# A change to a kernel

A Trainium2 kernel in raw Bass. Each change is traced through the code before it is run; then its result is given, and at the end why.

## The inputs

From the reference program:

~~~python
kernel_name = 'mk_xattn_ffn_d2_seqx_r8_7f0c51'
~~~

The reference program's inputs, by name, type and shape:

~~~text
x: float32 [32, 128, 128]
ctx_1024: float32 [32, 77, 128]
mask_1x1xSxS2_ik0: int32 [1, 1, 128, 77]
L0_xattn_wq: float32 [1024, 128]
L0_xattn_wk: float32 [256, 128]
L0_xattn_wv: float32 [256, 128]
L0_xattn_wo: float32 [128, 1024]
L0_xattn_q_norm_w: float32 [64]
L0_xattn_k_norm_w: float32 [64]
L0_ffn_wg: float32 [8, 128]
L0_ffn_w1: float32 [8, 256, 128]
L0_ffn_w3: float32 [8, 256, 128]
L0_ffn_w2: float32 [8, 128, 256]
L1_xattn_w_q: float32 [128, 128]
L1_xattn_w_k: float32 [128, 128]
L1_xattn_w_v: float32 [128, 128]
L1_xattn_w_o: float32 [128, 128]
L1_ffn_wqkv: float32 [2, 128, 1536]
L1_ffn_q_scale: float32 [2, 64]
L1_ffn_k_scale: float32 [2, 64]
L1_ffn_wo: float32 [2, 512, 128]
L1_ffn_ln_g: float32 [2, 128]
L1_ffn_ln_b: float32 [2, 128]
L1_ffn_w1: float32 [2, 128, 682]
L1_ffn_b1: float32 [2, 682]
L1_ffn_w2: float32 [2, 341, 128]
L1_ffn_b2: float32 [2, 128]
~~~

## The kernel

This version passes the check below. Parts that the changes do not touch are left out, as marked.

~~~python
from contextlib import ExitStack
import numpy as np
import concourse.bass as bass
from concourse import mybir
F32 = mybir.dt.float32
F32R = mybir.dt.float32r
BF16 = mybir.dt.bfloat16
I32 = mybir.dt.int32
U32 = mybir.dt.uint32
ALU = mybir.AluOpType
ACT = mybir.ActivationFunctionType
AX = mybir.AxisListType
NB = 32
T = 128
D = 128
SK = 77
H0, HK0, DH0 = 16, 4, 64
NE, INTER = 8, 256
NCH = NE * INTER // 128
H1, DH1 = 16, 8
DEPTH, HL, DL = 2, 8, 64
# ... lines 22 to 26 left out
ST = 8
# ... lines 28 to 31 left out
SEG = 2
NBS = NB // SEG
TB = NBS * T // 128
ROOM = NBS * T + 128
NT = TB * 2 + NE
# ... lines 37 to 40 left out
        self.i, self.phase, self.n, self.unroll, self.part = i, phase, n, unroll, part
        self.static = type(i) is int
# ... lines 43 to 53 left out
def pipeline(eng, n, lags, unroll, body, parts=None, between=None, first_step=0, last_step=None):
    assert lags % unroll == 0 and (n - lags) % unroll == 0
    ends = (parts or []) + [n]
    for i in range(first_step, lags):
        body(It(i, i % unroll, n, unroll, 0))
    for part, end in enumerate(ends):
        first = lags if part == 0 else ends[part - 1]
        assert (end - first) % unroll == 0
        if part > 0 and between is not None:
            between(part - 1)
        with eng.Fori(first, end - unroll + 1, unroll) as r:
            for u in range(unroll):
                body(It(r + u, u, n, unroll, part))
    for i in range(n, n + lags if last_step is None else last_step):
        body(It(i, i % unroll, n, unroll, len(ends) - 1))
    if between is not None and last_step is None:
        between(len(ends) - 1)
# ... lines 71 to 78 left out
def program(nc, out, x_in, ctx_in, mask_in, wq0_in, wkv0_in, wo0_in, nrm0_in, wg_in, w1e_in, w3e_in, w2e_in,
            l1_in, wqkv_in, qks_in, wol_in, lng_in, w1l_in, b1l_in, w2l_in,
            ident_in, band_in, rot_in, keyi_in, head_in):
    with ExitStack() as ctx:
# ... lines 83 to 94 left out
        R = [ctx.enter_context(nc.psum_tensor(f"slot{i}", [128, 2, 512], F32)) for i in range(4)]
        def bank(k):
            return R[k // 2][:, k % 2, :]
        X = at("X", [128, NB, D])
# ... lines 99 to 114 left out
        onesb = at("onesb", [128, 128], BF16)
        later = at("later", [128, 128])
        expert = at("expert", [128, NE])
        region = at("region", [128, NE])
        steps = at("steps", [128, NBS])
        order = at("order", [128, NE, NE])
        tile = at("tile", [128, NT])
        r_ = {}
# ... lines 123 to 140 left out
        h_ = {}
# ... lines 142 to 151 left out
        table = {}
# ... lines 153 to 167 left out
        st = at("st", [128, ST, 6])
# ... lines 169 to 260 left out
        d["v1"] = at("d_v1", [128, 4, HL, 65])
# ... lines 262 to 268 left out
        f["gt"] = at("f_gt", [128, 2, 3, 512])
# ... lines 270 to 281 left out
        ys = [nc.dram_tensor(f"answers{h}", (YROWS, D), F32, kind="Internal").ap() for h in range(SEG)]
        made = {}
        def S(name):
            if name not in made:
                made[name] = sem(name)
            return made[name]
        def load(e):
# ... lines 289 to 294 left out
            e.dma_start(X[:, 0:NB // 2, :], x_in[:, 0:half].rearrange("p (b d) -> p b d", d=D)).then_inc(S("x0_in"), 16)
# ... lines 296 to 298 left out
            e.dma_start(X[:, NB // 2:NB, :], x_in[:, half:2 * half].rearrange("p (b d) -> p b d", d=D)).then_inc(S("x1_in"), 16)
# ... lines 300 to 303 left out
            nothing = zero[:].unsqueeze(1).to_broadcast([128, ZROWS // 512, 512])
# ... lines 305 to 326 left out
        def split_expert_dve(e, n):
            e.wait_ge(S("high"), 7 + n + 1)
            e.tensor_tensor(half_of_experts(w13[1], n), staged_experts(n), half_of_experts(w13[0], n).bitcast(F32),
                            ALU.subtract).then_inc(S("split"), 1)
        def split_dve(e):
# ... lines 332 to 338 left out
            for n, ((hi, lo), w) in enumerate(((wq0, 1024), (wkv0, 512))):
                e.wait_ge(S("high"), n + 1)
                e.tensor_tensor(lo[:], stage[:, n, 0:w], hi[:].bitcast(F32), ALU.subtract).then_inc(S("split"), 1)
            e.memset(r_["Ms"][:], 0.0).then_inc(S("r_Ms"), 4)
            first_stats(e, 0)
            e.wait_ge(S("const_in"), 16 * N_CONST)
            e.tensor_scalar(maskb[:], mask[:].unsqueeze(1).to_broadcast([128, 4, SK]), 0.0, BAND, ALU.is_equal, ALU.mult)\
                .then_inc(S("const"), 1)
            e.tensor_tensor(a["wqk"][:], nrm0[:, 0:1], nrm0[:, 1:2], ALU.mult).then_inc(S("const"), 1)
# ... lines 348 to 350 left out
        def first_stats(e, n):
            b = n * ST
            e.wait_ge(S(f"x{2 * b // NB}_in"), 16)
            for u in range(ST):
                e.bn_stats(st[:, u, :], X[:, b + u, :]).then_inc(S("stat0"), 1)
            for u in range(ST):
                e.wait_ge(S("stat0"), b + u + 1)
                e.bn_aggr(agg[:, u, :], st[:, u, :]).then_inc(S("stat"), 1)
            e.wait_ge(S("stat"), b + ST)
            e.tensor_tensor(mv[:, b:b + ST, :], agg[:], eps[:], ALU.add).then_inc(S("var0"), 1)
# ... lines 361 to 365 left out
        def start_pool(e):
            for t, pattern, partition in ((later[:], [[1, 128]], -1), (expert[:], [[1, NE]], 0), (region[:], [[ROOM, NE]], 0),
                                          (steps[:], [[128, NBS]], 0), (order[:], [[1, NE], [-1, NE]], 0), (tile[:], [[1, NT]], 0)):
                e.iota(t, pattern, base=0, channel_multiplier=partition, allow_small_or_imprecise_dtypes=True).then_inc(S("counted"), 1)
            e.memset(onesb[:], 1.0).then_inc(S("counted"), 1)
            e.wait_ge(S("counted"), 7)
            e.tensor_scalar(upper[:], later[:], 0.0, None, ALU.is_gt).then_inc(S("counted"), 1)
            e.tensor_scalar(order[:], order[:], 0.0, None, ALU.is_ge).then_inc(S("counted"), 1)
# ... lines 374 to 378 left out
            e.sem_inc(S("apart"), 1)
        def passes(e, o, ws, xs):
            e.matmul(o, ws[1], xs[0], start=True, stop=False)
            e.matmul(o, ws[0], xs[1], start=False, stop=False)
# ... lines 383 to 388 stand in the diff
            e.wait_ge(S("counted"), 9)
            def router(it):
                b5, b6 = it.b(5), it.b(6)
                if b5 is None and b6 is None:
# ... lines 393 to 395 left out
                if it.static:
                    e.wait_ge(S("ac_add"), it.upto(5))
                if b6 is not None and it.m(6, GB) == 3:
                    e.wait_ge(S("r_v"), count(b6, 4, 4))
                    e.wait_ge(S("r_M"), count(b6))
                    e.wait_ge(S("r_Ms"), count(b6))
                    e.matmul(R[0][:, 0, 160:192], upper[:], r_["M"][:].rearrange("p a b -> p (a b)"), start=True, stop=False)
                    for j in range(GB):
                        for k in range(j):
                            e.matmul(R[0][:, 0, 160 + NE * j:168 + NE * j], onesb[:], r_["M"][:, k, :], start=False, stop=False)
                        mm = e.matmul(R[0][:, 0, 160 + NE * j:168 + NE * j], onesb[:], r_["Ms"][:, half_of(it, 6), :],
                                      start=False, stop=(j == GB - 1))
                    mm.then_inc(S("r_pf"), 4)
                if b5 is not None:
                    e.wait_ge(S("r_v"), count(b5, 1, 4))
                    e.transpose(R[0][:, 0, 0:128], r_["xn"][:, it.m(5, 8), :], ident[:]).then_inc(S("r_p"), 1)
            def logits(it):
                b = it.b(5)
# ... lines 414 to 419 stand in the diff
                    if it.seen(3):
                        e.wait_ge(S("ac_expa"), it.upto(3))
                else:
                    if it.seen(3):
# ... lines 424 to 429 left out
            def values(it, between=None):
                b = it.b(3)
                if b is not None:
                    if it.seen(1):
                        e.wait_ge(S("ac_v"), it.upto(1))
                    if it.static:
# ... lines 436 to 452 left out
            def output(it, routed=True):
                b = it.b(4)
                if b is not None:
                    if it.seen(1):
                        e.wait_ge(S("a_ev"), nth(it.upto(1), 4, 4))
                    if it.static:
                        if it.seen(5):
                            e.wait_ge(S("ac_add"), it.upto(5))
# ... lines 461 to 468 left out
            def body(it):
                b = it.b(2)
                if b is not None:
                    if it.seen(4):
                        e.wait_ge(S("ac_oTe"), it.upto(4))
                    if it.static:
# ... lines 475 to 482 left out
                if b is not None:
                    p = it.m(1, 2)
                    if it.seen(5):
                        e.wait_ge(S("ac_add"), it.upto(5))
                    if it.static:
# ... lines 488 to 508 left out
                if b is not None:
                    e.wait_ge(S("a_qTe"), count(b))
                    e.wait_ge(S("a_kTe"), count(b))
                    for half, slot in ((0, 2), (1, 3)):
# ... lines 513 to 516 left out
                            if it.seen(3):
                                e.wait_ge(S("ac_pTb"), it.upto(3))
                        for k in range(4):
                            c = 4 * half + k
                            mm = e.matmul(R[slot][:, k // 2, 2 * SK * (k % 2):2 * SK * (k % 2) + 2 * SK],
# ... lines 522 to 527 stand in the diff
                        e.wait_ge(S("a_ev"), nth(it.upto(1), 4, 4))
                b = it.b(0)
                if b is not None:
                    e.wait_ge(S("ac_xn"), count(b))
                    e.transpose(R[0][:, 1, 384:512], a["xn"][:, it.m(0, 2), :], ident[:]).then_inc(S("ac_xTp"), 1)
                b = it.b(1)
                if b is not None:
                    e.wait_ge(S("a_k"), count(b, 2, 2))
                    for c in range(4):
# ... lines 537 to 552 stand in the diff
            turned(tail[2], 0)
            output(tail[2], False)
            turned(tail[2], 1)
            values(tail[2])
            for i in range(1, HEAD):
                step(SEG * NT, 8, tiles, i)
                if i == 1:
                    output(tail[3], False)
                if i in (2, 4, 6):
                    e.wait_ge(S("ac_add"), NB)
                    if i > 2:
                        e.wait_ge(S("r_v"), count(NB - 5 + i // 2, 4, 4))
                    router(tail[1 + i // 2])
                if i in (3, 5, 7):
# ... lines 567 to 573 stand in the diff
        def a_scalar(e):
            def body(it):
                b = it.b(2)
                if b is not None:
                    e.wait_ge(S("a_qT"), count(b))
# ... lines 579 to 609 left out
                if it.static and it.i == NB + 2:
# ... lines 611 to 620 left out
                if it.static and 2 <= it.i <= 3:
                    split_expert_act(e, it.i - 2)
            pipeline(e, NB, 8, 4, body, [A_PART], last_step=NB + 2)
            tiles = b_scalar(e)
            step(SEG * NT, 4, tiles, 0)
            step(NB, 4, body, NB + 2)
            for i in range(1, HEAD):
                step(SEG * NT, 4, tiles, i)
# ... lines 629 to 638 left out
        def normalize(e, t, h, nk):
            p = t["p"][:, h, :]
            return e.tensor_tensor(p, p, t["rc"][:, h].unsqueeze(2).to_broadcast([128, h.stop - h.start, nk]), ALU.mult)
        def layernorm(e, src, dst, b, m):
            return e.tensor_scalar(dst[:, m:m + 1, :], rows(src, b), mv[:, bass.ds(b, 1), 0:1].rearrange("p a b -> p (a b)"),
                                   rs[:, bass.ds(b, 1)], ALU.subtract, ALU.mult)
        def a_vector(e):
            e.wait_ge(S("rs"), 1)
            def largest(b, it, half, slot):
                s = R[slot][:, :, 0:4 * SK].rearrange("p a (j k) -> p a j k", k=SK)
                h = slice(8 * half, 8 * half + 8)
                e.wait_ge(S(("ac_Sa", "ac_Sb")[half]), count(b))
                mx = R[slot][:, 0, 4 * SK:4 * SK + 8]
                e.tensor_reduce(mx, s, AX.X, ALU.max, negate=True).then_inc(S(("ac_mxa", "ac_mxb")[half]), 1)
                e.wait_ge(S("a_rq"), count(b))
                e.wait_ge(S(("ac_mxa", "ac_mxb")[half]), count(b))
                e.tensor_tensor(a["nm"][:, h], mx, a["rq"][:, it.m(2, 2), h], ALU.mult)\
# ... lines 656 to 658 left out
            def chosen(b):
                e.wait_ge(S("r_v"), count(b, 4, 4))
                e.tensor_copy(r_["id"][:, bass.ds(b - 3, GB), :], r_["ix"][:, :, 0:2]).then_inc(S("r_g"), 4)
                e.tensor_tensor(r_["dl"][:, bass.ds(b - 3, GB)], r_["mx"][:, :, 1], r_["mx"][:, :, 0], ALU.subtract)\
                    .then_inc(S("r_dl"), 4)
                e.wait_ge(S("r_g"), after_group(b, 1))
                e.tensor_tensor(r_["oh"][:].rearrange("p a b k -> p (a b) k"),
                                r_["id"][:, bass.ds(b - 3, GB), :].rearrange("p a b -> p (a b)").unsqueeze(2).to_broadcast([128, 2 * GB, NE]),
                                expert[:].unsqueeze(1).to_broadcast([128, 2 * GB, NE]), ALU.is_equal).then_inc(S("r_g"), 4)
                e.wait_ge(S("r_g"), after_group(b, 2))
                e.tensor_tensor(r_["M"][:], r_["oh"][:, :, 0, :], r_["oh"][:, :, 1, :], ALU.add).then_inc(S("r_M"), 4)
            def places(b, h, p):
                e.wait_ge(S("r_pf"), count(b))
                e.tensor_tensor(r_["pf"][:], R[0][:, 0, 160:192].rearrange("p (a b) -> p a b", b=NE),
                                region[:].unsqueeze(1).to_broadcast([128, GB, NE]), ALU.add).then_inc(S("r_ps"), 4)
                e.tensor_reduce(r_["red"][:], r_["M"][:].rearrange("p a b -> p b a"), AX.X, ALU.add).then_inc(S("r_g"), 4)
                e.wait_ge(S("r_ps"), count(b))
                for k in range(2):
                    i = e.tensor_tensor(r_["t"][:, :, k, :], r_["oh"][:, :, k, :], r_["pf"][:], ALU.mult)
                i.then_inc(S("r_g"), 4)
                e.wait_ge(S("r_g"), after_group(b, 3))
                e.tensor_tensor(r_["Ms"][:, h, :], r_["Ms"][:, h, :], r_["red"][:], ALU.add).then_inc(S("r_Ms"), 4)
                e.wait_ge(S("r_g"), after_group(b, 4))
# ... lines 682 to 724 stand in the diff
                flat2 = lambda t: t[:, b, :].rearrange("p a b -> p (a b)")
                e.wait_ge(S("h_dx"), 2 * h + 2)
                e.tensor_tensor(w["eq"][:], flat2(r_["id"]).unsqueeze(2).to_broadcast([128, 2 * NBS, NE]),
                                expert[:].unsqueeze(1).to_broadcast([128, 2 * NBS, NE]), ALU.is_equal).then_inc(S("r_w"), 1)
                e.wait_ge(S("r_w"), 4 * h + 1)
                e.tensor_tensor(w["eq"][:], w["eq"][:], w["dx"][:, h, :].unsqueeze(1).to_broadcast([128, 2 * NBS, NE]), ALU.mult)\
                    .then_inc(S("r_w"), 1)
                e.wait_ge(S("r_w"), 4 * h + 2)
                e.tensor_reduce(w["sh"][:], w["eq"][:], AX.X, ALU.add).then_inc(S("r_w"), 1)
                e.wait_ge(S("r_w"), 4 * h + 3)
                e.scalar_tensor_tensor(out=flat2(r_["pos"]), in0=w["sh"][:], scalar=0.0, in1=flat2(r_["pr"]),
                                       op0=ALU.add, op1=ALU.add).then_inc(S("r_w"), 1)
            def sums(b, half):
                h = slice(8 * half, 8 * half + 8)
                e.wait_ge(S(("ac_expa", "ac_expb")[half]), count(b))
                e.tensor_reduce(a["sum"][:, h], a["p"][:, h, :], AX.X, ALU.add).then_inc(S("a_sum"), 1)
                e.wait_ge(S("a_sum"), count(b, 1 + 2 * half, 4))
                e.reciprocal(a["rc"][:, h], a["sum"][:, h]).then_inc(S("a_sum"), 1)
            def row_normed(it):
                b5 = it.b(5)
                if b5 is not None:
# ... lines 746 to 749 left out
                    layernorm(e, X, r_["xn"], b5, it.m(5, 8)).then_inc(S("r_v"), 1)
# ... lines 751 to 778 left out
            def added(it):
                b = it.b(4)
                if b is not None:
                    e.wait_ge(S("ac_wo"), count(b))
                    e.tensor_tensor(rows(X, b), rows(X, b), R[0][:, 0:1, 0:128], ALU.add).then_inc(S("ac_add"), 1)
            def measured(it):
                b = it.b(4)
                if b is not None:
                    e.wait_ge(S("ac_add"), count(b))
                    apart(e)
                    e.bn_stats(st[:, 0, :], rows(X, b)).then_inc(S("ac_bn"), 1)
                    stats_tail(e, b, S("ac_bn"), S("ac_ag"), S("ac_ve"))
            def body(it):
                b = it.b(0)
                if b is not None:
                    layernorm(e, X, a["xn"], b, it.m(0, 2)).then_inc(S("ac_xn"), 1)
                b = it.b(1)
                if b is not None:
                    e.wait_ge(S("a_ev"), count(b, 2, 4))
                    e.tensor_reduce(a["ssk"][0:SK, :], a["sqk"][0:SK, :].rearrange("p (h d) -> p h d", d=DH0),
                                    AX.X, ALU.add).then_inc(S("a_var"), 1)
                    e.wait_ge(S("a_var"), count(b, 1, 4))
                    e.tensor_scalar(a["vvk"][0:SK, :], a["ssk"][0:SK, :], 1.0 / DH0, RMS_EPS, ALU.mult, ALU.add)\
# ... lines 802 to 804 left out
                b = it.b(2)
                if b is not None:
                    largest(b, it, 0, 2)
                row_turned(it)
                b = it.b(2)
# ... lines 810 to 815 stand in the diff
                if b is not None:
                    sums(b, 0)
                b = it.b(0)
                if b is not None:
# ... lines 820 to 824 left out
                    e.tensor_tensor(a["xT"][1][:, it.m(0, 2), :], R[0][:, 1, 384:512],
                                    a["xT"][0][:, it.m(0, 2), :].bitcast(F32), ALU.subtract).then_inc(S("ac_xl"), 1)
                b = it.b(1)
                if b is not None:
                    e.wait_ge(S("a_pj"), count(b, 3, 3))
                    for odd in range(2):
                        o = slice(64 * odd, 64 * odd + 64)
                        i = e.tensor_scalar(a["kb"][o, it.m(1, 2), :, SK * odd:SK * odd + SK],
                                            R[0][o, 1, 0:4 * SK].rearrange("p (g k) -> p g k", k=SK), a["wqk"][o, 0:1], None, ALU.mult)
# ... lines 834 to 836 left out
                if b is not None:
                    e.wait_ge(S("a_ev"), count(b, 1, 4))
                    e.tensor_reduce(a["ssq"][:], a["sq"][:].rearrange("p (h d) -> p h d", d=DH0), AX.X, ALU.add)\
                        .then_inc(S("a_var"), 1)
                b = it.b(1)
                if b is not None:
                    e.wait_ge(S("a_var"), count(b, 3, 4))
                    if past(b - 1):
                        e.wait_ge(S("a_rq"), count(b - 1))
                    e.tensor_scalar(a["vvq"][:], a["ssq"][:], 1.0 / DH0, RMS_EPS, ALU.mult, ALU.add)\
                        .then_inc(S("a_var"), 1)
                b = it.b(2)
# ... lines 849 to 854 stand in the diff
                    if it.i < NB // ST - 1:
# ... lines 856 to 864 stand in the diff
                e.wait_ge(S("r_w"), 9)
# ... lines 866 to 872 stand in the diff
            added(tail[2])
            second_half(tail[2])
            measured(tail[2])
            row_normed(tail[2])
            for i in range(1, HEAD):
                step(SEG * NT, 4, tiles, i)
# ... lines 879 to 884 left out
                    row_chosen(tail[1 + i // 2])
                    if i < 7:
                        row_normed(tail[2 + i // 2])
                if i == 7:
# ... lines 889 to 900 stand in the diff
            e.wait_ge(bn, count(b, j + 1, k, base))
            apart(e)
            e.bn_aggr(agg[:, 0, :], st[:, 0, :]).then_inc(ag, 1)
            e.wait_ge(ag, count(b, j + 1, k, base))
            e.tensor_tensor(rows(mv, b), agg[:, 0:1, :], eps[:, 0:1, :], ALU.add).then_inc(vs, 1)
# ... lines 906 to 909 left out
        def half_of(it, lag):
            if it.static:
                return (it.i - lag) // NBS
            return (A_PART + it.phase - lag) // NBS if it.part else 0
# ... lines 914 to 923 left out
        def a_pool(e):
            e.wait_ge(S("ctx_in"), 16)
            def body(it):
                if it.static and it.i == 7:
                    e.wait_ge(S("cleared0"), 16)
                b = it.b(1)
                if b is not None:
# ... lines 931 to 936 left out
                    e.tensor_tensor(a["kn"][0:SK, :, :, :],
                                    a["kr"][0:SK, :].rearrange("p (h d) -> p h d", d=DH0).unsqueeze(2).to_broadcast([SK, 4, 2, DH0]),
                                    a["rk"][0:SK, :].unsqueeze(2).unsqueeze(3).to_broadcast([SK, 4, 2, DH0]),
                                    ALU.mult).then_inc(S("a_k"), 1)
                if it.static and 1 <= it.i < NB // ST:
# ... lines 942 to 947 left out
                if b is not None:
                    e.wait_ge(S("a_sum"), count(b, 2, 4))
                    normalize(e, a, slice(0, 8), SK).then_inc(S("ac_na"), 1)
                b = it.b(2)
                if b is not None:
                    e.wait_ge(S("a_sum"), count(b, 4, 4))
                    normalize(e, a, slice(8, 16), SK).then_inc(S("ac_nb"), 1)
# ... lines 955 to 967 left out
            pipeline(e, NB, 16, 8, body, [A_PART], cleared)
        def split_context(e, t, it, b):
# ... lines 970 to 975 left out
            e.tensor_tensor(t["c"][1][:, m:m + 1, :], rows(ctx_sb, b), t["c"][0][:, m:m + 1, :].bitcast(F32),
                            ALU.subtract).then_inc(S("ac_cl"), 1)
        LAST = SEG * NT - 1
        def first_batch(it, lag, upto=0):
            return it.static and 0 <= it.i - lag <= upto
        def tile_bank(it):
            return bank(1) if it.static else bank(it.m(0, 2))
        def b_tensor(e):
            t = g_
            expert_of = [e.alloc_register(f"expert_of{j}") for j in range(8)]
            def body(it):
                b = it.b(0)
                if b is not None:
# ... lines 989 to 993 left out
                    elif it.static:
# ... lines 995 to 1000 left out
                if b is not None:
                    q = it.m(1, 2)
                    if it.m(1, 4) == 0:
                        e.load(expert_of[it.m(1, 8):it.m(1, 8) + 4], table["expert"][0:1, bass.ds(b, 4)])
# ... lines 1005 to 1060 left out
        def b_vector(e):
            t = g_
            def body(it):
                b = it.b(0)
                if b is not None:
                    q = it.m(0, 2)
                    e.wait_ge(S("b_xh"), count(b))
                    e.tensor_tensor(t["xT"][1][:, q, :], tile_bank(it)[:, 0:128], t["xT"][0][:, q, :].bitcast(F32), ALU.subtract)\
                        .then_inc(S("b_xl"), 1)
                b = it.b(1)
                if b is not None:
# ... lines 1072 to 1075 left out
                    e.tensor_tensor(t["g"][:, q, :], bank(2 + q)[:, INTER:2 * INTER], t["s"][:, q, :], ALU.mult).then_inc(S("b_g"), 1)
# ... lines 1077 to 1084 left out
        def b_sync(e):
            t = g_
            read_at = [e.alloc_register(f"read_at{j}") for j in range(4)]
            def body(it):
                b = it.b(0)
                if b is not None:
# ... lines 1091 to 1096 left out
                    e.dma_start(t["x"][:, m, :], xs[min(it.part, 1)][bass.ds(k, 128), :]).then_inc(S(f"b_x{m}"), 16)
# ... lines 1098 to 1104 left out
            def routed(h):
                if h < SEG:
                    e.wait_ge(S("r_tab"), 3 * h + 3)
                    for j in range(2 * GB):
                        e.wait_ge(S(f"r_sc{j}"), 16 * (NBS // GB) * (h + 1))
# ... lines 1110 to 1120 left out
        def split_layers_dve(e, n):
            half, cols, (hi, lo), _ = d_weights[n]
            e.wait_ge(S("high"), 9 + n + 1)
            e.tensor_tensor(lo[:], stage[:, half, cols], hi[:].bitcast(F32), ALU.subtract).then_inc(S("split"), 1)
        def c_tensor(e):
            t = c_
            def body(it):
# ... lines 1128 to 1179 left out
                if it.b(5) is not None or it.b(2) is not None or it.b(6) is not None:
# ... lines 1181 to 1184 left out
                    if it.seen(7):
                        e.wait_ge(S("ac_add"), it.upto(7, NB))
# ... lines 1187 to 1210 left out
        def c_scalar(e):
            t = c_
            def body(it):
                if it.static and it.i == 3:
# ... lines 1215 to 1227 left out
                if b is not None:
                    e.wait_ge(S("c_proj"), count(b))
                    e.activation(t["qT"][0][:, it.m(3, 2), :], R[0][:, 0, 0:128], ACT.Copy, scale=float(DH1) ** -0.5)
# ... lines 1231 to 1239 left out
        def c_vector(e):
            t = c_
            e.wait_ge(S("r_w"), 11)
            def largest(b, half, slot):
                s = R[slot][:, :, 0:4 * SK].rearrange("p a (j k) -> p a j k", k=SK)
                e.wait_ge(S(("ac_Sa", "ac_Sb")[half]), count(b, base=NB))
                e.tensor_reduce(t["nm"][:, 8 * half:8 * half + 8], s, AX.X, ALU.max, negate=True)\
                    .then_inc(S(("ac_mxa", "ac_mxb")[half]), 1)
            def body(it):
                b = it.b(2)
                if b is not None:
                    e.wait_ge(S("c_rs"), count(b))
                    layernorm(e, X, t["xn"], b, it.m(2, 2)).then_inc(S("ac_xn"), 1)
# ... lines 1253 to 1257 left out
                if b is not None:
                    m = it.m(1, 4)
                    e.wait_ge(S(f"r_sc{m}"), 8 * (b - m) + 32 + 4 * NB)
                    for k in range(2):
                        if k == 1:
                            e.wait_ge(S("c_mix"), count(b, 1, 2))
                        e.scalar_tensor_tensor(out=rows(X, b), in0=t["yg"][:, m, k:k + 1, :], scalar=r_["w"][:, k, bass.ds(b, 1)],
                                               in1=rows(X, b), op0=ALU.mult, op1=ALU.add).then_inc(S("c_mix"), 1)
                    e.wait_ge(S("c_mix"), count(b, 2, 2))
                    apart(e)
                    e.bn_stats(st[:, 1, :], rows(X, b)).then_inc(S("c_st"), 1)
                    e.wait_ge(S("c_st"), count(b, 1, 3))
                    apart(e)
                    e.bn_aggr(agg[:, 1, :], st[:, 1, :]).then_inc(S("c_st"), 1)
                    e.wait_ge(S("c_st"), count(b, 2, 3))
                    e.tensor_tensor(rows(mv, b), agg[:, 1:2, :], eps[:, 1:2, :], ALU.add).then_inc(S("c_st"), 1)
                b = it.b(3)
                if b is not None:
                    e.wait_ge(S("ac_v"), count(b, base=NB))
                    e.scalar_tensor_tensor(out=t["qT"][1][:, it.m(3, 2), :], in0=R[0][:, 0, 0:128], scalar=float(DH1) ** -0.5,
                                           in1=t["qT"][0][:, it.m(3, 2), :].bitcast(F32), op0=ALU.mult, op1=ALU.subtract)\
                        .then_inc(S("c_sp"), 1)
                    e.tensor_tensor(t["kl"][:], R[0][:, 0, 128:128 + SK], t["kh"][:].bitcast(F32), ALU.subtract)\
                        .then_inc(S("c_sp"), 1)
                    blocks = head[:].unsqueeze(2).to_broadcast([128, 4, SK])
                    e.tensor_tensor(t["kb"][0][:, it.m(3, 2), :, :], t["kh"][:].bitcast(F32).unsqueeze(1).to_broadcast([128, 4, SK]),
                                    blocks, ALU.mult)
                    e.wait_ge(S("c_sp"), count(b, 2, 3))
                    e.tensor_tensor(t["kb"][1][:, it.m(3, 2), :, :], t["kl"][:].unsqueeze(1).to_broadcast([128, 4, SK]),
                                    blocks, ALU.mult).then_inc(S("c_sp"), 1)
# ... lines 1288 to 1294 left out
                if b3 is not None:
# ... lines 1296 to 1298 left out
                    e.tensor_tensor(t["oT"][:, it.m(5, 2), :], R[0][:, 1, 0:128], t["rcT"][:], ALU.mult).then_inc(S("ac_oTe"), 1)
# ... lines 1300 to 1302 left out
                if b4 is not None:
                    e.tensor_tensor(rows(X, b4), rows(X, b4), R[0][:, 1:2, 256:384], ALU.add).then_inc(S("ac_add"), 1)
                if b4 is not None:
                    e.wait_ge(S("ac_add"), count(b4, base=NB))
                    apart(e)
                    e.bn_stats(st[:, 0, :], rows(X, b4)).then_inc(S("ac_bn"), 1)
                    stats_tail(e, b4, S("ac_bn"), S("ac_ag"), S("ac_ve"), base=NB)
                if it.static and it.i in (5, 6):
                    l = it.i - 5
                    e.tensor_tensor(T1[:, l, :, :], rot[:, 0, :, :], qks[:, l, 0, :, :], ALU.mult).then_inc(S("d_con"), 1)
                    e.tensor_tensor(T2[:, l, :, :], rot[:, 1, :, :], qks[:, l, 1, :, :], ALU.mult).then_inc(S("d_con"), 1)
# ... lines 1314 to 1324 stand in the diff
                if part == 0:
                    for m in range(2):
                        e.wait_ge(S(f"b_out{m}"), 16 * SEG * NT // 4)
            def body(it):
                b = it.b(0)
                if b is not None:
# ... lines 1331 to 1337 left out
                    for k in range(2):
                        e.indirect_dma_start(c_["yg"][:, m, k, :], None, ys[it.part][:, :],
# ... lines 1340 to 1355 left out
            return body, [NBS], second_half
# ... lines 1357 to 1366 left out
        def slot_free(e, l, n):
            if l == 0:
                if n == 0:
                    e.wait_ge(S("ac_add"), count(NB - 1, base=NB))
# ... lines 1371 to 1379 left out
        def da_tensor(e, l):
            t, B = d, NB * l
            def body(it):
                if it.static and it.i == 0 and l == 0:
                    e.wait_ge(S("split"), 8)
                    e.wait_ge(S("d_con"), 7)
# ... lines 1386 to 1423 left out
                if b is not None:
# ... lines 1425 to 1427 left out
                    for h in range(HL):
                        o = DL * (h % 2)
                        mm = e.matmul(R[2][:, h % 2, 128 * (h // 2):128 * (h // 2) + 128], t["qT"][o:o + DL, h // 2, :],
                                      t["qT"][o:o + DL, 4 + h // 2, :], start=False, stop=(h >= HL - 2))
# ... lines 1432 to 1443 left out
                if b is not None:
                    e.wait_ge(S("d_pT"), count(b, base=B))
                    for h in range(HL):
                        mm = e.matmul(R[3][:, h // 4, 65 * (h % 4):65 * (h % 4) + 65], t["pT"][:, 4 * (h % 2) + h // 2, :],
                                      t["v1"][:, it.m(5, 4), h, :], start=True, stop=True)
# ... lines 1449 to 1467 left out
        def da_scalar(e, l):
            t, B = d, NB * l
            def body(it):
# ... lines 1471 to 1483 left out
                if b is not None:
# ... lines 1485 to 1487 left out
                    e.activation(t["v1"][:, it.m(2, 4), :, 0:DL], R[1][:, 0, :].rearrange("p (a b) -> p a b", b=DL), ACT.Copy)\
# ... lines 1489 to 1507 left out
        def da_vector(e, l):
            t, B = d, NB * l
            def body(it):
# ... lines 1511 to 1526 left out
                if b is not None and l == 0:
# ... lines 1528 to 1531 left out
                    e.tensor_scalar(rows(Z, b), rows(X, b), mv[:, bass.ds(b, 1), 0:1].rearrange("p a b -> p (a b)"),
                                    rs[:, bass.ds(b, 1)], ALU.subtract, ALU.mult).then_inc(S("d_zn"), 1)
# ... lines 1534 to 1542 left out
                if b is not None:
# ... lines 1544 to 1549 left out
                    e.tensor_tensor(t["nm"][:].rearrange("p (a j) -> p a j", a=2), R[1][:, 0, 0:8].rearrange("p (a j) -> p a j", a=2),
                                    t["r"][:, it.m(4, 4), 0:8].rearrange("p (j a) -> p a j", a=2), ALU.mult).then_inc(S("d_max"), 1)
# ... lines 1552 to 1560 left out
                if b is not None:
# ... lines 1562 to 1566 left out
                    e.tensor_tensor(t["on"][:, it.m(5, 2), :].rearrange("p (a j k) -> p a j k", a=2, j=4), o[:, :, :, 0:64],
                                    rc.unsqueeze(3).to_broadcast([128, 2, 4, 64]), ALU.mult).then_inc(S("d_div"), 1)
                b = it.b(7)
                if b is not None:
# ... lines 1571 to 1573 left out
                    e.bn_stats(st[:, 0, :], rows(H2, b)).then_inc(S("ac_bn"), 1)
                    stats_tail(e, b, S("ac_bn"), S("ac_ag"), S("ac_ve"), base=B + 2 * NB)
                b = it.b(6)
                if b is not None:
                    e.wait_ge(S("d_wo"), count(b, base=B))
                    e.tensor_tensor(rows(Z, b), rows(Z, b), R[1][:, 1:2, 0:128], ALU.add).then_inc(S("d_add"), 1)
            return body
        def da_pool(e, l):
            t, B = d, NB * l
            def body(it):
                b = it.b(2)
                if b is not None:
                    p = it.m(2, 2)
                    e.wait_ge(S("d_rot"), count(b, 1, 3, base=B))
                    e.tensor_tensor(t["A"][:, p, :], t["A"][:, p, :], t["B"][:, p, :], ALU.add).then_inc(S("d_key"), 1)
# ... lines 1589 to 1601 left out
        def da_sync(e, l):
            B = NB * l
            if l == 0:
                e.wait_ge(S("d_con"), 7)
# ... lines 1606 to 1696 left out
        def df_vector(e, l):
            t, B = f, NG * l
            def body(it, parts=range(3)):
                if it.static and it.i == 1 and 0 in parts:
                    e.memset(t["gt"][64:96, :, 2, :], 1.0).then_inc(S("f_con"), 1)
                    e.wait_ge(S("f_con"), l + 1)
                for c in parts:
# ... lines 1704 to 1708 left out
                        e.scalar_tensor_tensor(out=t["gt"][0:n, it.m(1, 2), c, :], in0=hidden(c)[0:n, 0, :],
                                               scalar=b1l[0:n, l, c:c + 1], in1=t["gl"][c][0:n, :], op0=ALU.add, op1=ALU.mult)\
# ... lines 1711 to 1723 left out
                    if b is not None and c == 0:
                        zr = Z[:, bass.ds(b * GB, GB), :]
                        e.wait_ge(S("f_y"), count(b, base=B))
                        e.tensor_tensor(zr, zr, R[0][:, 0, :].rearrange("p (a b) -> p a b", b=128), ALU.add).then_inc(S("f_add"), 1)
                        if l == DEPTH - 1:
# ... lines 1729 to 1732 left out
                            e.tensor_tensor(t["o"][:, m, :].rearrange("p (a b) -> p a b", b=128), zr, X[:, bass.ds(b * GB, GB), :],
                                            ALU.add).then_inc(S("f_o"), 1)
# ... lines 1735 to 1882 left out
    both = lambda x, y: np.concatenate([x, y], axis=-1)
# ... lines 1884 to 1903 left out
~~~

## The check

Each version is built for the chip and then run in the instruction-level simulator with its race detector on. The run must end, and the outputs must be finite and agree with the reference within bounds. A version can fail by a data race, a semaphore race, a deadlock, NaN or inf, wrong values, a read of memory that it has not written, or a refusal by the build. The simulator fills memory that was never written with NaN and refuses most reads of bytes that still belong to an earlier tile. The race detector takes semaphore waits and drains, with what follows from them, as order. Queue order serves between TensorE's matmuls and transposes, except in the row-tile case below; on another engine it does not order a compute instruction's write after an earlier compute instruction's read, whatever the distance. It also counts as data races, when nothing orders them, two engines on one PSUM bank and 32-partition quadrant, reads included; two matmuls from different row tiles of one tiling mode into one bank and quadrant; and two Pool instructions in which different Q7 cores both read or both write the same 16 partitions, the cores being counted from each operand's start partition. A wait on an engine's compute instruction covers its earlier compute instructions. Most reads of SBUF or PSUM bytes last written under another tensor's name are refused, padding included.

## Change 1, to the kernel above

~~~diff
--- before.py
+++ after.py
@@ -383,6 +383,8 @@
             return e.matmul(o, ws[0], xs[0], start=False, stop=True)
         A_PART = 24
         HEAD = 16
+        def after_half(it):
+            return it.phase if it.part == 1 and not (it.static and it.i >= NB) else None
         def a_tensor(e):
             e.wait_ge(S("split"), 2)
             e.wait_ge(S("const"), 4)
@@ -414,6 +416,10 @@
                 if b is not None:
                     e.wait_ge(S("r_v"), count(b, 2, 4))
                     e.matmul(R[0][:, 0, 128:128 + NE], r_["xT"][:], wg[:], start=True, stop=True).then_inc(S("r_p"), 1)
+            def totals(h):
+                e.wait_ge(S("ac_add"), (A_PART - 4 if h == 0 else NB))
+                e.wait_ge(S("r_Ms"), 4 + NBS * (h + 1))
+                e.matmul(R[0][:, 0, 192:192 + NE], onesb[:], r_["Ms"][:, h, :], start=True, stop=True).then_inc(S("r_n"), 1)
             def turned(it, half):
                 b, slot = it.b(3), (2, 3)[half]
                 if half == 0:
@@ -522,6 +528,8 @@
                                           a["qT"][:, c, :], a["kb"][:, it.m(2, 2), c // 2, :], start=True, stop=True)
                         mm.then_inc(S(("ac_Sa", "ac_Sb")[half]), 1)
                 router(it)
+                if after_half(it) == 0:
+                    totals(0)
                 values(it, lambda: logits(it))
                 if it.b(0) is not None or it.b(1) is not None:
                     if it.seen(1):
@@ -537,16 +545,12 @@
                         mm = e.transpose(R[0][:, 1, SK * c:SK * c + SK],
                                          a["kn"][0:SK, c, :, :].rearrange("p a b -> p (a b)"), ident[0:SK, 0:SK])
                     mm.then_inc(S("a_pj"), 1)
+                if after_half(it) == 0:
+                    e.wait_ge(S("r_nr"), 1)
                 output(it)
                 if it.static and it.i == 3:
                     e.wait_ge(S("late_in"), 16 * N_LATE)
-            def totals(h):
-                e.wait_ge(S("ac_add"), (A_PART - 4 if h == 0 else NB))
-                e.wait_ge(S("r_Ms"), 4 + NBS * (h + 1))
-                e.matmul(R[0][:, 0, 192:192 + NE], onesb[:], r_["Ms"][:, h, :], start=True, stop=True).then_inc(S("r_n"), 1)
-                if h == 0:
-                    e.wait_ge(S("r_nr"), h + 1)
-            pipeline(e, NB, 8, 8, body, [A_PART], totals, last_step=NB + 2)
+            pipeline(e, NB, 8, 8, body, [A_PART], last_step=NB + 2)
             tiles = b_tensor(e)
             tail = [It(NB + i, (NB + i) % 8, NB, 8, 1) for i in range(6)]
             step(SEG * NT, 8, tiles, 0)
@@ -567,7 +571,7 @@
                     logits(tail[1 + i // 2])
                 if i == 9:
                     router(tail[5])
-                if i == 11:
+                if i == 10:
                     totals(1)
             e.wait_ge(S("r_nr"), SEG)
             return tiles
@@ -682,43 +686,45 @@
                 e.tensor_reduce(r_["pr"][:, bass.ds(b - 3, GB), :], r_["t"][:], AX.X, ALU.add).then_inc(S("r_g"), 16)
                 e.wait_ge(S("r_g"), after_group(b, 8))
                 e.tensor_copy(r_["ps"][:, p, :, :], r_["pr"][:, bass.ds(b - 3, GB), :]).then_inc(S("r_at"), 4)
-            def tables(h):
+            def tables(h, piece):
                 w = h_
                 n = slice(NT * h, NT * h + NT)
-                e.wait_ge(S("r_n"), h + 1)
-                e.tensor_tensor(w["gt"][:], R[0][:, 0, 192:192 + NE].unsqueeze(2).to_broadcast([128, NE, NBS]),
-                                steps[:].unsqueeze(1).to_broadcast([128, NE, NBS]), ALU.is_gt).then_inc(S("r_nr"), 1)
-                e.wait_ge(S("r_nr"), h + 1)
-                e.tensor_reduce(w["nt"][:], w["gt"][:], AX.X, ALU.add).then_inc(S("h_"), 1)
-                e.wait_ge(S("h_"), 9 * h + 1)
-                e.tensor_tensor(w["cm"][:], order[:], w["nt"][:].unsqueeze(1).to_broadcast([128, NE, NE]), ALU.mult).then_inc(S("h_"), 1)
-                e.wait_ge(S("h_"), 9 * h + 2)
-                e.tensor_reduce(w["cu"][:], w["cm"][:], AX.X, ALU.add).then_inc(S("h_"), 1)
-                e.wait_ge(S("h_"), 9 * h + 3)
-                e.tensor_tensor(w["ge"][:], tile[:].unsqueeze(2).to_broadcast([128, NT, NE]),
-                                w["cu"][:].unsqueeze(1).to_broadcast([128, NT, NE]), ALU.is_ge).then_inc(S("h_"), 1)
-                e.wait_ge(S("h_"), 9 * h + 4)
-                e.tensor_reduce(w["et"][:], w["ge"][:], AX.X, ALU.add).then_inc(S("h_"), 1)
-            def tables_rest(h):
-                w = h_
-                n = slice(NT * h, NT * h + NT)
-                e.tensor_tensor(w["gn"][:], w["ge"][:], w["nt"][:].unsqueeze(1).to_broadcast([128, NT, NE]), ALU.mult).then_inc(S("h_"), 1)
-                e.wait_ge(S("h_"), 9 * h + 6)
-                e.tensor_reduce(w["st"][:], w["gn"][:], AX.X, ALU.add).then_inc(S("h_"), 1)
-                e.tensor_scalar(table["expert"][:, n], w["et"][:], float(NE - 1), None, ALU.min).then_inc(S("r_tab"), 1)
-                e.wait_ge(S("h_"), 9 * h + 7)
-                e.tensor_tensor(w["of"][:], tile[:], w["st"][:], ALU.subtract).then_inc(S("h_"), 1)
-                e.wait_ge(S("h_"), 9 * h + 8)
-                e.tensor_scalar(w["of"][:], w["of"][:], 128.0, None, ALU.mult).then_inc(S("h_"), 1)
-                e.wait_ge(S("h_"), 9 * h + 9)
-                e.scalar_tensor_tensor(out=w["ba"][:], in0=w["et"][:], scalar=float(ROOM), in1=w["of"][:], op0=ALU.mult, op1=ALU.add)\
-                    .then_inc(S("r_tab"), 1)
-                e.wait_ge(S("r_tab"), 3 * h + 2)
-                e.tensor_scalar(table["read"][:, n], w["ba"][:], float(NE * ROOM), None, ALU.min).then_inc(S("r_tab"), 1)
-                e.tensor_tensor(w["dx"][:, h, :], w["cu"][:], w["nt"][:], ALU.subtract).then_inc(S("h_dx"), 1)
-                e.wait_ge(S("h_dx"), 2 * h + 1)
-                e.scalar_tensor_tensor(out=w["dx"][:, h, :], in0=w["dx"][:, h, :], scalar=128.0, in1=region[:], op0=ALU.mult,
-                                       op1=ALU.subtract).then_inc(S("h_dx"), 1)
+                if piece == 0:
+                    e.wait_ge(S("r_n"), h + 1)
+                    e.tensor_tensor(w["gt"][:], R[0][:, 0, 192:192 + NE].unsqueeze(2).to_broadcast([128, NE, NBS]),
+                                    steps[:].unsqueeze(1).to_broadcast([128, NE, NBS]), ALU.is_gt).then_inc(S("r_nr"), 1)
+                if piece == 1:
+                    e.wait_ge(S("r_nr"), h + 1)
+                    e.tensor_reduce(w["nt"][:], w["gt"][:], AX.X, ALU.add).then_inc(S("h_"), 1)
+                    e.wait_ge(S("h_"), 9 * h + 1)
+                    e.tensor_tensor(w["cm"][:], order[:], w["nt"][:].unsqueeze(1).to_broadcast([128, NE, NE]), ALU.mult).then_inc(S("h_"), 1)
+                    e.wait_ge(S("h_"), 9 * h + 2)
+                    e.tensor_reduce(w["cu"][:], w["cm"][:], AX.X, ALU.add).then_inc(S("h_"), 1)
+                if piece == 2:
+                    e.wait_ge(S("h_"), 9 * h + 3)
+                    e.tensor_tensor(w["ge"][:], tile[:].unsqueeze(2).to_broadcast([128, NT, NE]),
+                                    w["cu"][:].unsqueeze(1).to_broadcast([128, NT, NE]), ALU.is_ge).then_inc(S("h_"), 1)
+                    e.wait_ge(S("h_"), 9 * h + 4)
+                    e.tensor_reduce(w["et"][:], w["ge"][:], AX.X, ALU.add).then_inc(S("h_"), 1)
+                if piece == 3:
+                    e.tensor_tensor(w["gn"][:], w["ge"][:], w["nt"][:].unsqueeze(1).to_broadcast([128, NT, NE]), ALU.mult).then_inc(S("h_"), 1)
+                    e.wait_ge(S("h_"), 9 * h + 6)
+                    e.tensor_reduce(w["st"][:], w["gn"][:], AX.X, ALU.add).then_inc(S("h_"), 1)
+                if piece == 4:
+                    e.tensor_scalar(table["expert"][:, n], w["et"][:], float(NE - 1), None, ALU.min).then_inc(S("r_tab"), 1)
+                    e.wait_ge(S("h_"), 9 * h + 7)
+                    e.tensor_tensor(w["of"][:], tile[:], w["st"][:], ALU.subtract).then_inc(S("h_"), 1)
+                    e.wait_ge(S("h_"), 9 * h + 8)
+                    e.tensor_scalar(w["of"][:], w["of"][:], 128.0, None, ALU.mult).then_inc(S("h_"), 1)
+                    e.wait_ge(S("h_"), 9 * h + 9)
+                    e.scalar_tensor_tensor(out=w["ba"][:], in0=w["et"][:], scalar=float(ROOM), in1=w["of"][:], op0=ALU.mult, op1=ALU.add)\
+                        .then_inc(S("r_tab"), 1)
+                    e.wait_ge(S("r_tab"), 3 * h + 2)
+                    e.tensor_scalar(table["read"][:, n], w["ba"][:], float(NE * ROOM), None, ALU.min).then_inc(S("r_tab"), 1)
+                    e.tensor_tensor(w["dx"][:, h, :], w["cu"][:], w["nt"][:], ALU.subtract).then_inc(S("h_dx"), 1)
+                    e.wait_ge(S("h_dx"), 2 * h + 1)
+                    e.scalar_tensor_tensor(out=w["dx"][:, h, :], in0=w["dx"][:, h, :], scalar=128.0, in1=region[:], op0=ALU.mult,
+                                           op1=ALU.subtract).then_inc(S("h_dx"), 1)
             def answers(h):
                 w = h_
                 b = slice(NBS * h, NBS * h + NBS)
@@ -810,6 +816,8 @@
                 if b is not None:
                     largest(b, it, 1, 3)
                 row_chosen(it)
+                if after_half(it) == 0:
+                    tables(0, 0)
                 group_placed(it)
                 group_chosen(it)
                 b = it.b(2)
@@ -849,6 +857,8 @@
                 if b is not None:
                     sums(b, 1)
                 measured(it)
+                if after_half(it) in (0, 1, 2, 3):
+                    tables(0, 1 + after_half(it))
                 if it.static and it.i < NB // ST:
                     if it.i >= 2:
                         split_expert_dve(e, it.i - 2)
@@ -856,9 +866,6 @@
                         first_stats(e, it.i + 1)
                     else:
                         e.wait_ge(S("rs"), NB // ST)
-            def both_tables(h):
-                tables(h)
-                tables_rest(h)
             def shares():
                 e.wait_ge(S("r_ex"), 1)
                 e.tensor_scalar(r_["w"][:, 0, :], r_["dn"][:], 1.0, None, ALU.add).then_inc(S("r_w"), 1)
@@ -866,7 +873,7 @@
                 e.reciprocal(r_["w"][:, 0, :], r_["w"][:, 0, :]).then_inc(S("r_w"), 1)
                 e.wait_ge(S("r_w"), 10)
                 e.tensor_tensor(r_["w"][:, 1, :], r_["dn"][:], r_["w"][:, 0, :], ALU.mult).then_inc(S("r_w"), 1)
-            pipeline(e, NB, 16, 8, body, [A_PART], both_tables, last_step=NB + 2)
+            pipeline(e, NB, 16, 8, body, [A_PART], last_step=NB + 2)
             tiles = b_vector(e)
             tail = [It(NB + i, (NB + i) % 8, NB, 8, 1) for i in range(6)]
             step(SEG * NT, 4, tiles, 0)
@@ -889,12 +896,11 @@
                     group_chosen(tail[4])
                 if i == 10:
                     group_placed(tail[5])
-                if i == 12:
-                    tables(1)
-                if i == 13:
-                    tables_rest(1)
-                if i >= 14:
-                    answers(i - 14)
+                if i == 8:
+                    answers(0)
+                if 11 <= i < HEAD:
+                    tables(1, i - 11)
+            answers(1)
             shares()
             return tiles
         def stats_tail(e, b, bn, ag, vs, k=1, j=0, base=0):
@@ -1314,11 +1320,11 @@
             return body
         def c_pool(e):
             e.wait_ge(S("ac_add"), count(NB - 1))
+            e.wait_ge(S("r_w"), 11)
             e.memset(c_["vz"][:], 0.0).then_inc(S("c_const"), 1)
-            e.memset(d["v1"][:], 1.0).then_inc(S("d_con"), 1)
+            e.memset(d["v1"][:, :, :, DL:DL + 1], 1.0).then_inc(S("d_con"), 1)
             e.memset(d["z"][0:1, :, 64:128], 0.0).then_inc(S("d_con"), 1)
             e.memset(H2[0:1, :, 64:128], 0.0).then_inc(S("d_con"), 1)
-            e.wait_ge(S("r_w"), 8)
             for m in range(2):
                 e.wait_ge(S(f"b_out{m}"), 16 * NT // 4)
             def second_half(part):
~~~

### Trace

1. Hunks in order.
- `after_half(it)`: returns the phase in loop part 1, otherwise None.
- a_tensor: `totals` moves up and loses its inner `r_nr` wait. It writes bank 0 columns 192:200 and increments `r_n`.
- a_tensor body: `totals(0)` goes between `router(it)` and `values(...)`. A wait `r_nr >= 1` goes before `output(it)`. The `between` call is dropped.
- Tail: `totals(1)` moves from i=11 to i=10.
- `tables(h)` and `tables_rest(h)` become five pieces (`h_`, `r_nr`, `r_tab`, `h_dx`).
- a_vector body: `tables(0, 0)` after `row_chosen`, pieces 1 to 4 after `measured`.
- Vector tail: `answers(0)` at i=8, `tables(1, i-11)` at i=11..15, `answers(1)` after the loop.
- c_pool: the wait `r_w >= 11` comes first, and the `v1` memset is narrowed to column 64.

2. Does `after_half` fire exactly once per phase? Tensor: `pipeline(e, NB, 8, 8, ...)` with ends [24, 32] runs part 0 over 8..23 and part 1 over 24..31, which is one trip. Vector: lags 16, part 0 over 16..23 and part 1 over 24..31, one trip. Prologue objects have part 0. Epilogue and `tail` objects have part 1 but are static with i >= 32, giving None. So phase 0 is i=24, once on each engine, and phases 1 to 3 are i=25..27.

3. The waits of `totals(0)`: `ac_add >= 20` is met by `added` of block 19, at vector step 23. `r_Ms >= 4 + 16 = 20`: the memset gives 4 and four groups give 16, the fourth ending at block 15, whose matmul is at i=21. Both values are attainable, so no hang arises here. Does later work spoil Ms half 0? `half_of(it, 6)` in part 1 at phase 1 is (24+1-6)//16 = 1, so the group of i=25 goes to half 1.

4. What stands in bank 0 when the matmul of `totals(0)` issues? At i=24 `router(it)` has b5=19, b6=18. The test `it.m(6, GB) == 3` gives 18 mod 4 = 2, so no prefix matmul. Then `e.wait_ge(S("r_v"), count(b5, 1, 4))` and `e.transpose(R[0][:, 0, 0:128], r_["xn"]..., ident[:]).then_inc(S("r_p"), 1)` write bank 0, all 128 partitions.

5. Who consumes that transpose? `logits` waits `r_v` at `count(b, 2, 4)` and then uses `r_["xT"]` as operand. The first `r_v` increment of a block is the `layernorm` in `row_normed`. The second must therefore be the copy out of R[0][:, 0, 0:128] into `xT`, in vector's `row_turned(it)`. That function's body is among lines left out, but the counts, the name and the operand fix it: TensorE cannot read PSUM, and the `r_v` steps shown are vector work.

6. Is that vector read ordered against the new matmul? On TensorE the order is: transpose (block 19), `totals(0)`, `values` with `logits` inside it. The wait for the vector copy, `r_v` at `count(19, 2, 4)`, stands in `logits`, after `totals(0)`. The waits of `totals(0)` itself are `ac_add >= 20` and `r_Ms >= 20`. Block 19's `added` comes before its `layernorm`, which the transpose already waited for. Ms reached 20 still earlier. Neither wait therefore says anything about the copy. From the other side, the copy can wait for the transpose's `r_p`; the `totals` matmul increments `r_n`, which vector waits for only in `tables(0, 0)`, after `row_turned` and `row_chosen`.

7. Could disjoint columns save it? The matmul writes columns 192:200 on partitions 0..127, and the copy reads columns 0:128 of the same 2 KiB bank. The Trainium skill's PSUM page says two engines on one bank and quadrant collide even at disjoint columns, with no arbitration. Here PE write and VectorE read share all four quadrants of bank 0. With `xT` read by `logits` only after the wait, nothing else orders the two.

8. Does the passing placement avoid this? There `totals` stood between trips: step 23's `output(19)` had been issued, `ac_add >= 20` meant vector had read bank 0 for that block, and block 19's transpose had not been issued. The wait drained the bank. Inside the body at i=24 the same number 20 is stale because the transpose refills the bank first.

9. The prefix matmul as comparison: at i=25 it precedes the transpose of b5=20. Vector reads it in `group_placed`, after `row_turned`, which has consumed that transpose. That sequence is ordered; the new one reverses it.

10. The other end: `output(it)` writes bank 0 after `r_nr >= 1`, the increment on the vector read of columns 192:200. `logits` writes bank 0 after `totals`, and `row_chosen` sits ahead of `tables(0, 0)` on vector, so its result must be consumed first. `r_n` arrives without needing `r_nr`. No cycle.

11. Tail: `totals(1)` at i=10 waits `r_Ms >= 36`, whose last increment follows the read of columns 160:192 through `r_ps`. `router(tail[5])` at i=9 has b5=32, out of range, so no transpose is pending. This place closes.

12. Pieces: `h_` counts run nt 1, cm 2, cu 3, ge 4, et 5, gn 6, st 7, of 8 and 9. The expert table in piece 4 reads `et`, count 5, covered by the wait for 6 in piece 3. `answers(0)` brings `r_w` to 4, `answers(1)` to 8, shares to 11. c_pool's wait for 11 is reachable, as vector's shown tail waits on nothing from c_pool.

13. `v1`: column DL=64 is set to 1.0, and columns 0:64 are written by scalar's activation `t["v1"][:, it.m(2, 4), :, 0:DL]` before `d_pT`'s product reads all 65. All bytes have a writer under this name.

14. Forecast: the met fault is at i=24, the `totals(0)` matmul into bank 0 against vector's copy of block 19's transpose, with no semaphore between them on any schedule. The remaining doubt is only the unseen body of `row_turned`. The detector should report a PSUM bank conflict, a data race.

Verdict before the run: it fails with a data race (chance of passing: 13 in 100).

### Result

The version failed with a data race.

~~~text
PsumBankConflict: PSUM bank conflict (core 0): DVE READ(slot0) and the earlier PE WRITE(slot0) both use PSUM bank 0, partitions 0-31, and nothing orders them: the earlier instruction is PE instruction #1464 and engine DVE is only synchronized with PE instructions through #1463.
Prior Instruction I-12944 :  PE Matmult wait:S[r_Ms]>=20 out=[dt.float32@slot0_set+192:[[1024, 128], [1, 8]]] in=[dt.bfloat16@r_Ms_80_set:[[16, 128], [1, 8]], dt.bfloat16@onesb_66_set:[[128, 128], [1, 128]]] start_tensor_calc=True stop_tensor_calc=True tile_size=(128, 128) tile_position=(0, 0)  update:S[r_n]++1
Current Instruction I-5160 : DVE TensorCopy wait:S[r_p]>=39 out=[dt.float32@r_xT_74_set:[[128, 128], [1, 128]]] in=[dt.float32@slot0_set:[[1024, 128], [1, 128]]]  update:S[r_v]++1
~~~

## Trying a fix

Step 6 of the trace found it. The earlier PE write is the `totals(0)` matmul, waiting `r_Ms` at 20; the DVE read is block 19's `r_xT` copy, waiting `r_p` at 39. The matmul must wait for that copy's `r_v`, before `logits` refills bank 0.

~~~diff
--- before.py
+++ after.py
@@ -530,4 +530,5 @@
                 router(it)
                 if after_half(it) == 0:
+                    e.wait_ge(S("r_v"), count(it.b(5), 2, 4))
                     totals(0)
                 values(it, lambda: logits(it))
~~~

The new wait is the one `logits` already makes for the same block, so the copy ends before the `totals(0)` matmul starts. Vector reaches the copy on `r_p` from the transpose already issued, so no cycle appears. The later read in `tables(0, 0)` is held by `r_n` and `r_nr`. The remaining risk is a fault hidden by this one, in the tail or in left-out lines around `v1`. Chance of passing: 80 in 100.

The patched version passed the check.

The run confirms that one added wait before `totals(0)` closes the conflict; the patched version was not run on a chip. The patch cures the fault and keeps every hunk. In the body of i=24, `values` now also waits behind the copy. "The matmul must wait for that copy's `r_v`" is too strong: issuing it before the transpose, as in step 9, would also order them. No run tested the other hunks alone.

## Why change 1 failed

Two engines on one PSUM bank and 32-partition quadrant need order between them, even at disjoint columns; the check's text makes no exception for columns, and the Trainium skill's PSUM page says that the hardware does not arbitrate. Before the change `totals` ran between the trips and awaited `r_nr` before the next trip's transpose, so the copy's wait on that transpose covered the matmul too. On the chip harm can come when the two overlap.

The trace in hindsight. The forecast made before the first run was right. Step 6 decided it: the matmul's waits say nothing of the copy, and the wait in `logits` comes too late. Step 5 inferred the copy in the left-out body of `row_turned`; the printed TensorCopy from `slot0` into `r_xT_74`, updating `r_v`, confirms it. Steps 10 to 13 fit the pass of the patched version, which keeps the tail, the pieces, c_pool's wait and the narrowed memset. Step 13's order of the `v1` writes rested partly on left-out waits. Step 1's "comes first" for c_pool's wait holds against the memsets, not against the wait on `ac_add`, which still stands ahead of it.

To carry over. When a PSUM write moves within one engine's stream, check whether it now falls after the instruction whose semaphore the other engine awaits before using that bank; a wait on an engine's compute instruction covers its earlier compute instructions, not the next one, and disjoint columns of one bank and quadrant do not help. If the write does fall after it, it needs an order of its own against the other engine's use, such as the patch's wait.
